# A change to a kernel

A Trainium2 kernel in raw Bass for eight cores. Each change is traced through the code before it is run; then its result is given, and at the end why.

## The inputs

From the reference program:

~~~python
kernel_name = 'mk_dlrm_tower_d1_rec_r8_51d1a9'
~~~

The reference program's inputs, by name, type and shape, before any split over the cores:

~~~text
dense_ctx: float32 [512, 16]
ids: int32 [512, 8]
tbl_0: float32 [1250, 1024]
tbl_1: float32 [1250, 1024]
tbl_2: float32 [1250, 1024]
tbl_3: float32 [1250, 1024]
tbl_4: float32 [12500, 1024]
tbl_5: float32 [1250, 1024]
tbl_6: float32 [1250, 1024]
tbl_7: float32 [1250, 1024]
W_top1: float32 [1040, 512]
b_top1: float32 [512]
W_top2: float32 [512, 256]
b_top2: float32 [256]
W_top3: float32 [256, 1]
L0_rec_Wn1: float32 [1024, 1024]
L0_rec_bn1: float32 [1024]
L0_rec_Wn2: float32 [1024, 1024]
L0_rec_bn2: float32 [1024]
L0_rec_Wa1: float32 [2048, 1024]
L0_rec_ba1: float32 [1024]
L0_rec_Wa2: float32 [1024, 1024]
L0_rec_ba2: float32 [1024]
L0_rec_Wo1: float32 [2048, 1024]
L0_rec_bo1: float32 [1024]
L0_rec_Wo2: float32 [1024, 1024]
L0_rec_bo2: float32 [1024]
L0_rec_not_idx: int32 [2]
L0_rec_and_pairs: int32 [2, 2]
L0_rec_or_pairs: int32 [1, 2]
~~~

## The kernel

This version passes the check below.

~~~python
from contextlib import ExitStack
import concourse.bass as bass
from concourse import mybir
ALU = mybir.AluOpType
ACT = mybir.ActivationFunctionType
AX = mybir.AxisListType
F32 = mybir.dt.float32
F32R = mybir.dt.float32r
I32 = mybir.dt.int32
CORES = 8
P = 128
R = 512 // CORES
H = 1024
KT = H // P
KH = KT // 2
NF = 8
NPAIR = 6
NG = NF // 2
NE = NF + 2
D1, D2, DC = 512, 256, 16
BANK = 512
SQ = 32
HALVES = ((0, KH), (KH, KH))
A2_PARTS = ((0, KH), (4, 2), (6, 2))
QUARTERS = ((0, KH), (KT, KH), (KH, KH), (KT + KH, KH))
def by_rows(layer, parts):
    return [(layer, k, n, c, BANK) for k, n in parts for c in (0, BANK)]
UNITS = (by_rows("n1", HALVES) + by_rows("n2", HALVES) + by_rows("a1", QUARTERS) + by_rows("o1", QUARTERS)
         + by_rows("a2", A2_PARTS)
         + [("o2", k, 2, 0, BANK) for k in (0, 2, 4, 6)]
         + [("o2", 0, KH, BANK, BANK // 2), ("o2", KH, KH, BANK, BANK // 2)]
         + [("t1", 0, 2, 0, D1), ("t1", 2, 2, 0, D1)]
         + [("o2", k, n, BANK + BANK // 2, BANK // 2) for k, n in ((0, 4), (4, 2), (6, 2))]
         + [("t1", 4, 2, 0, D1), ("t1", 6, 1, 0, D1), ("t1", 7, 1, 0, D1), ("t2", 0, 2, 0, D2), ("t2", 2, 2, 0, D2)])
N_UNIT = len(UNITS)
FIRST = {name: [v[0] for v in UNITS].index(name) for name in ("n1", "n2", "a1", "o1", "a2", "o2", "t1", "t2")}
U_N1, U_N2, U_A1, U_O1, U_A2, U_O2, U_T1, U_T2 = FIRST.values()
SPLIT = [u for u in range(N_UNIT) if UNITS[u][0] not in ("t1", "t2")]
U_Z = (U_O2 + 3, U_O2 + 5, SPLIT[-1])
Z_PARTS = ((0, 4), (4, 2), (6, 2))
UNIT = KHUNIT = KH * BANK
RAW_COLUMNS = 9 * UNIT
HI_COLUMNS = 4 * UNIT
IN_FLIGHT = 16
TOP_AT = 20
def split_no(u):
    return SPLIT.index(u)
def unit_columns(u):
    return UNITS[u][2] * UNITS[u][4]
def ring_places(units, columns):
    at, after, head = {}, {}, 0
    for u in units:
        n = unit_columns(u)
        if head + n > columns:
            head = 0
        at[u] = head
        after[u] = max([v + 1 for v in at if v != u and at[v] < head + n and head < at[v] + unit_columns(v)], default=0)
        head += n
    return at, after
RAW_AT, RAW_AFTER = ring_places(range(N_UNIT), RAW_COLUMNS)
HI_AT, HI_AFTER = ring_places(SPLIT, HI_COLUMNS)
B_N1, B_N2, B_A1, B_O1, B_A2, B_O2 = range(6)
SEL_N1, SEL_N2, SEL_A1, SEL_O1, SEL_Z = range(5)
N_SEL = 5
N_BIAS = 6
EK = 2 * N_BIAS
X_W = H
X_TIMES = X_W
X_LESS = X_TIMES + 2 * N_SEL
X_COLS = X_LESS + 1
TOP_K = DC + 1
T_1, T_2, T_IN = 0, D1, D1 + D2
T_COLS = T_IN + R
I_IDS = 0
I_OFFS = I_IDS + NG
I_FIELD = I_OFFS + NG
I_MINE = I_FIELD + NF
I_COLS = I_MINE + 1
C_IDENT, C_SUM = 0, P
C_FIELD_NO = C_SUM + R
C_SECOND = C_FIELD_NO + NF
C_W3 = C_SECOND + 1
C_COLS = C_W3 + D2 // P
WARM_UP = 36
def program(nc, table, ints, consts, extras, top, stream, out):
    V = table.shape[0]
    with ExitStack() as ctx:
        used = [(nc.sbuf_base + 63) // 64 * 64]
        def place(name, shape, dt, at=None):
            size = 4
            for n in shape[1:]:
                size *= n
            if at is None:
                at = used[0]
                used[0] += (size + 31) // 32 * 32
            return nc.alloc_sbuf_tensor_at(name, shape, dt, offset=at)
        def area(size):
            at = used[0]
            used[0] += size
            return at
        at_ring = area(RAW_COLUMNS * 4)
        w_raw = place("w_raw", [P, RAW_COLUMNS], F32, at_ring)
        w_lo = place("w_lo", [P, RAW_COLUMNS], F32R, at_ring)
        w_hi = place("w_hi", [P, HI_COLUMNS], F32R)
        at_x, at_hid = area(2 * H * 4), area(2 * H * 4)
        x = place("x", [P, 2, KT, P], F32R, at_x)
        hid = place("hid", [P, 2, KT, P], F32R, at_hid)
        and1 = [place("and_first", [P, 2, KT, P], F32R, at_x), place("and_second", [P, 2, KT, P], F32R, at_hid)]
        at_rows = [area(H * 4) for _ in range(NG)]
        e_rows = [place(f"e_rows{g}", [P, H], F32, at_rows[g]) for g in range(NG)]
        rest = e_rows[0]
        or1 = place("or1", [P, 2, KT, 2, R], F32R)
        entries = place("entries", [P, KT, NE, R], F32)
        rows_a = place("rows_a", [P, H], F32)
        rows_b = place("rows_b", [P, H], F32, at_rows[2])
        t_rows = place("t_rows", [P, H], F32)
        at_st = area(3 * KT * 2 * R * 4)
        and2 = place("and2", [P, KT, 2, R], F32R, at_st)
        or2 = place("or2", [P, KT, 2, R], F32R, at_st + KT * 2 * R * 4)
        z = place("z", [P, KT, R], F32, at_st + 2 * KT * 2 * R * 4)
        extras_raw = place("extras_raw", [EK, X_COLS], F32, at_st)
        top_sb = place("top_sb", [TOP_K, T_COLS], F32)
        h1 = place("h1", [P, D1 // P, R], F32)
        h2 = place("h2", [P, D2 // P, R], F32)
        ex_hi = place("ex_hi", [EK, X_W], F32R)
        ex = place("ex", [EK, X_W], F32R)
        sel = place("sel", [EK, N_SEL, P], F32R)
        con = place("con", [P, C_COLS], F32)
        y_row = place("y_row", [1, R], F32)
        ints_i = place("ints_i", [P, I_COLS], I32)
        ints_f = place("ints_f", [P, I_COLS], F32)
        e_idx = place("e_idx", [P, NG], I32)
        slot_n0 = place("slot_n0", [P, NPAIR], F32)
        slot_n1 = place("slot_n1", [P, NPAIR], F32)
        slot_in = place("slot_in", [P, NPAIR], F32)
        slot_up = place("slot_up", [P, NPAIR], F32)
        slot_add = place("slot_add", [P, NPAIR], F32)
        slot_no = place("slot_no", [P, NPAIR], F32)
        slot_entry = place("slot_entry", [P, NPAIR], I32)
        slot_is = place("slot_is", [P, NPAIR, NF], F32)
        is_n0 = place("is_n0", [P, NF], F32)
        is_n1 = place("is_n1", [P, NF], F32)
        in_not = place("in_not", [P, NF], F32)
        paired = place("paired", [P, NF], F32)
        unpaired = place("unpaired", [P, NF], F32)
        n_paired = place("n_paired", [P, 1], F32)
        count = place("count", [P, 1], F32)
        inv_count = place("inv_count", [P, 1], F32)
        used_up = place("used_up", [P, NF], F32)
        alone = place("alone", [P, NF], F32)
        w_rest = place("w_rest", [P, NG], F32)
        is_mine = place("is_mine", [P, NF], F32)
        t_pick = place("t_pick", [P, NF], F32)
        t_sum = place("t_sum", [P, 1], F32)
        same = place("same", [P, 1], F32)
        again = place("again", [P, 1], F32)
        t_once = place("t_once", [P, 1], F32)
        w_t = place("w_t", [P, 1], F32)
        nc.sbuf_tensor("fence", [P, used[0] - nc.sbuf_base], mybir.dt.uint8).__enter__()
        acc = [ctx.enter_context(nc.psum_tensor(f"acc{i}", [P, H], F32)) for i in range(2)]
        tps = [ctx.enter_context(nc.psum_tensor(f"tps{i}", [P, KT, P], F32)) for i in range(2)]
        def halved(h):
            return slice(h * KH, (h + 1) * KH)
        sums = [[t[:, h * KH:h * KH + KH // 2, :].rearrange("p k (j b) -> p (k j) b", j=2) for h in range(2)] for t in tps]
        h1_ps = [tps[1][:, f // 2 * KH, f % 2 * R:f % 2 * R + R] for f in range(D1 // P)]
        z_ps = [acc[0][:, 0:BANK], acc[0][:, BANK:BANK + BANK // 2], acc[1][:, 0:BANK // 2]]
        z_tps = [tps[0][:, 0:2, :].rearrange("p k (j b) -> p (k j) b", j=2), tps[0][:, KH, :].rearrange("p (k b) -> p k b", k=2),
                 tps[0][:, 2, :].rearrange("p (k b) -> p k b", k=2)]
        h2_ps = [acc[1][:, BANK + f * R:BANK + f * R + R] for f in range(D2 // P)]
        y_ps = acc[1][0:1, BANK + P:BANK + P + R]
        ident = con[:, C_IDENT:C_IDENT + P]
        half_sum = con[:, C_SUM:C_SUM + R]
        field_no = con[:, C_FIELD_NO:C_FIELD_NO + NF]
        pair_fields = ints_f[:, I_FIELD + 2:I_FIELD + NF]
        n0, n1 = ints_f[:, I_FIELD:I_FIELD + 1], ints_f[:, I_FIELD + 1:I_FIELD + 2]
        def sem(name):
            return ctx.enter_context(nc.semaphore(name))
        ints_in, consts_in, top_in = sem("ints_in"), sem("consts_in"), sem("top_in")
        extras_in = sem("extras_in")
        raw_in = [sem(f"raw_in{i}") for i in range(IN_FLIGHT)]
        hi_set, lo_set, unit_used = sem("hi_set"), sem("lo_set"), sem("unit_used")
        extras_hi, extras_lo = sem("extras_hi"), sem("extras_lo")
        prep, idx_set, entry_set = sem("prep"), sem("idx_set"), sem("entry_set")
        rows_in = [sem(f"rows_in{g}") for g in range(NG)]
        rest_weights, rest_added = sem("rest_weights"), sem("rest_added")
        emb_tp, emb_set, emb_late = sem("emb_tp"), [sem("emb_set0"), sem("emb_set1")], sem("emb_late")
        x_hi, x_lo = sem("x_hi"), sem("x_lo")
        n1_rows, hid_tp, hid_hi, hid_lo = sem("n1_rows"), sem("hid_tp"), sem("hid_hi"), sem("hid_lo")
        n2_rows, t_tp, t_set = sem("n2_rows"), sem("t_tp"), [sem("t_set0"), sem("t_set1")]
        slot_hi, slot_lo = sem("slot_hi"), sem("slot_lo")
        a1_rows, and_tp, and_hi, and_lo = sem("a1_rows"), sem("and_tp"), sem("and_hi"), sem("and_lo")
        o1_rows, or_tp, or_hi, or_lo = sem("o1_rows"), sem("or_tp"), sem("or_hi"), sem("or_lo")
        z_rows, z_tp, z_set = sem("z_rows"), sem("z_tp"), sem("z_set")
        h1_done, h1_set, h2_done, h2_set = sem("h1_done"), sem("h1_set"), sem("h2_done"), sem("h2_set")
        y_done, y_set, stored = sem("y_done"), sem("y_set"), sem("stored")
        HI, LO = 0, 1
        block = ctx.enter_context(nc.Block())
        @block.sync
        def _(sp):
            sp.dma_start(ints_i[:], ints).then_inc(ints_in, 16)
            at = 0
            for u in range(N_UNIT):
                n = unit_columns(u)
                if u in (1, 2):
                    sp.wait_ge(rows_in[u - 1], 16)
                after = max(RAW_AFTER[u], u - IN_FLIGHT + 1)
                if after > 0:
                    sp.wait_ge(unit_used, after)
                sp.dma_start(w_raw[:, RAW_AT[u]:RAW_AT[u] + n],
                             stream[at:at + P * n].rearrange("(p c) -> p c", p=P)).then_inc(raw_in[u % IN_FLIGHT], 16)
                at += P * n
                if u == TOP_AT:
                    sp.dma_start(top_sb[:], top).then_inc(top_in, 16)
            sp.wait_ge(stored, 16)
        @block.gpsimd
        def _(pool):
            pool.wait_ge(idx_set, 1)
            for g in range(NG):
                pool.indirect_dma_start(e_rows[g][:], None, table, bass.IndirectOffsetOnAxis(ap=e_idx[:, g:g + 1], axis=0),
                                        bounds_check=V - 1, oob_is_err=False).then_inc(rows_in[g], 16)
        @block.tensor
        def _(pe):
            def bank(a, b):
                return acc[a][:, b * BANK:(b + 1) * BANK]
            def part_of(x, part, k0):
                return lambda i: x[:, part, k0 + i, :]
            def both_of(x, k0):
                return lambda i: x[:, k0 + i].rearrange("p j b -> p (j b)")
            def hi_pass(u, dst, x_of, stop=False):
                pe.wait_ge(hi_set, split_no(u) + 1)
                _, _, tiles, _, n = UNITS[u]
                for i in range(tiles):
                    ins = pe.matmul(dst, x_of(i), w_hi[:, HI_AT[u] + i * n:HI_AT[u] + (i + 1) * n], start=False, stop=stop and i == tiles - 1)
                return ins
            def lo_pass(u, dst, x_of, stop=False):
                pe.wait_ge(lo_set, split_no(u) + 1)
                _, _, tiles, _, n = UNITS[u]
                for i in range(tiles):
                    ins = pe.matmul(dst, x_of(i), w_lo[:, RAW_AT[u] + i * n:RAW_AT[u] + (i + 1) * n], start=False, stop=stop and i == tiles - 1)
                return ins
            def bias(dst, n, b, kind, start=True):
                pe.matmul(dst, sel[:, kind, :], ex[:, b * BANK:b * BANK + n], start=start, stop=False)
            def transposes(tp, rows, h, done):
                for k in range(h * KH, (h + 1) * KH):
                    ins = pe.transpose(tp[:, k, :], rows[:, k * P:(k + 1) * P], ident)
                ins.then_inc(done, 1)
            def summed_transposes(dst, rows, done):
                for k in range(KH):
                    ins = pe.matmul(dst[:, k, :], rows[:, k * P:(k + 1) * P], half_sum, start=True, stop=True)
                ins.then_inc(done, 1)
            def busy(n):
                for _ in range(n):
                    pe.transpose(tps[1][:, KT - 1, :], ident, ident)
            pe.wait_ge(consts_in, 16)
            busy(WARM_UP)
            for g in range(NG):
                pe.wait_ge(rows_in[g], 16)
                for h in range(2):
                    if g >= 2:
                        pe.wait_ge(emb_set[h], g - 1)
                    transposes(tps[g % 2], e_rows[g], h, emb_tp)
            pe.wait_ge(extras_lo, 1)
            for b in range(2):
                bias(bank(0, b), BANK, b, SEL_N1)
                bias(bank(1, b), BANK, b, SEL_N2)
            for i in range(4):
                u, h, b = U_N1 + i, i // 2, i % 2
                pe.wait_ge(x_hi, 2 * h + 2)
                hi_pass(u, bank(0, b), part_of(x, HI, h * KH))
                lo_pass(u, bank(0, b), part_of(x, HI, h * KH))
                if i == 3:
                    pe.wait_ge(n1_rows, 1)
                    transposes(tps[0], rows_a, 0, hid_tp)
                pe.wait_ge(x_lo, 2 * h + 2)
                hi_pass(u, bank(0, b), part_of(x, LO, h * KH), h == 1).then_inc(unit_used, 1)
            for i in range(4):
                u, h, b = U_N2 + i, i // 2, i % 2
                pe.wait_ge(hid_hi, h + 1)
                hi_pass(u, bank(1, b), part_of(hid, HI, h * KH))
                lo_pass(u, bank(1, b), part_of(hid, HI, h * KH))
                if i == 0:
                    pe.wait_ge(n1_rows, 2)
                    transposes(tps[0], rows_a, 1, hid_tp)
                    for c in range(2):
                        bias(bank(0, c), BANK, c, SEL_A1)
                if i == 3:
                    pe.wait_ge(n2_rows, 1)
                    transposes(tps[1], t_rows, 0, t_tp)
                pe.wait_ge(hid_lo, h + 1)
                hi_pass(u, bank(1, b), part_of(hid, LO, h * KH), h == 1).then_inc(unit_used, 1)
            for i in range(8):
                u, q, b = U_A1 + i, i // 2, i % 2
                xs, k0 = and1[q % 2], q // 2 * KH
                pe.wait_ge(slot_hi, 2 * q + 2)
                hi_pass(u, bank(0, b), part_of(xs, HI, k0))
                lo_pass(u, bank(0, b), part_of(xs, HI, k0))
                if i == 0:
                    pe.wait_ge(n2_rows, 2)
                    transposes(tps[1], t_rows, 1, t_tp)
                pe.wait_ge(slot_lo, 2 * q + 2)
                hi_pass(u, bank(0, b), part_of(xs, LO, k0), q == 3).then_inc(unit_used, 1)
            for b in range(2):
                bias(bank(1, b), BANK, b, SEL_O1)
            for i in range(8):
                u, q, b = U_O1 + i, i // 2, i % 2
                pe.wait_ge(slot_hi, 9 + q % 2)
                pe.wait_ge(slot_lo, 9 + q % 2)
                xs = both_of(or1[:, q % 2], q // 2 * KH)
                hi_pass(u, bank(1, b), xs)
                lo_pass(u, bank(1, b), xs, q == 3).then_inc(unit_used, 1)
                if i in (1, 2):
                    pe.wait_ge(a1_rows, i)
                    summed_transposes(sums[0][i - 1], rows_a[:, (i - 1) * BANK:i * BANK], and_tp)
                if i == 3:
                    for c in range(2):
                        pe.matmul(z_ps[c], sel[:, SEL_Z, :], ex[:, c * BANK:c * BANK + (BANK, BANK // 2)[c]], start=True, stop=False)
                if i == 5:
                    pe.wait_ge(top_in, 16)
                    for h in range(2):
                        pe.wait_ge(t_set[h], 1)
                    for f in range(D1 // P):
                        pe.matmul(h1_ps[f], top_sb[:, T_1 + f * P:T_1 + (f + 1) * P], top_sb[:, T_IN:T_IN + R], start=f % 2 == 0, stop=False)
            for u in range(U_A2, U_O2):
                _, k0, tiles, c0, _ = UNITS[u]
                pe.wait_ge(and_hi, k0 // KH + 1)
                pe.wait_ge(and_lo, k0 // KH + 1)
                xs = both_of(and2, k0)
                if c0 == 0:
                    hi_pass(u, z_ps[0], xs)
                    lo_pass(u, z_ps[0], xs).then_inc(unit_used, 1)
                else:
                    if k0 == 0:
                        pe.wait_ge(o1_rows, 1)
                        pe.matmul(z_ps[2], sel[:, SEL_Z, :], ex[:, BANK + BANK // 2:H], start=True, stop=False)
                    pe.wait_ge(hi_set, split_no(u) + 1)
                    for i in range(2 * tiles):
                        at = HI_AT[u] + i * BANK // 2
                        pe.matmul(z_ps[1 + i % 2], xs(i // 2), w_hi[:, at:at + BANK // 2], start=False, stop=False)
                    pe.wait_ge(lo_set, split_no(u) + 1)
                    for i in range(2 * tiles):
                        at = RAW_AT[u] + i * BANK // 2
                        ins = pe.matmul(z_ps[1 + i % 2], xs(i // 2), w_lo[:, at:at + BANK // 2], start=False, stop=False)
                    ins.then_inc(unit_used, 1)
                if u in (U_A2 + 1, U_A2 + 2):
                    pe.wait_ge(and_lo, 2)
                    pe.wait_ge(o1_rows, u - U_A2)
                    summed_transposes(sums[0][u - U_A2 - 1], rows_b[:, (u - U_A2 - 1) * BANK:(u - U_A2) * BANK], or_tp)
            def o2_unit(u):
                _, k0, tiles, c0, n = UNITS[u]
                pe.wait_ge(or_hi, k0 // KH + 1)
                pe.wait_ge(or_lo, k0 // KH + 1)
                part = 0 if c0 < BANK else 1 if c0 == BANK else 2
                hi_pass(u, z_ps[part], both_of(or2, k0))
                lo_pass(u, z_ps[part], both_of(or2, k0), u in U_Z).then_inc(unit_used, 1)
            def t1_unit(u):
                _, k0, tiles, _, _ = UNITS[u]
                pe.wait_ge(raw_in[u % IN_FLIGHT], 16 * (u // IN_FLIGHT + 1))
                for k in range(k0, k0 + tiles):
                    for f in range(D1 // P):
                        at = (k - k0) * D1 + f * P
                        ins = pe.matmul(h1_ps[f], w_raw[:, RAW_AT[u] + at:RAW_AT[u] + at + P], z[:, k, :], start=False, stop=k == KT - 1 and f % 2 == 1)
                        if k == KT - 1 and f == 1:
                            ins.then_inc(h1_done, 1)
                return ins
            def z_transposes(part):
                k0, tiles = Z_PARTS[part]
                pe.wait_ge(z_rows, part + 1)
                for k in range(tiles):
                    ins = pe.matmul(z_tps[part][:, k, :], rows_a[:, (k0 + k) * P:(k0 + k + 1) * P], half_sum, start=True, stop=True)
                ins.then_inc(z_tp, 1)
            for u in range(U_O2, U_Z[1]):
                o2_unit(u)
            z_transposes(0)
            o2_unit(U_Z[1])
            for f in range(D2 // P):
                pe.matmul(h2_ps[f], top_sb[:, T_2 + f * P:T_2 + (f + 1) * P], top_sb[:, T_IN:T_IN + R], start=f == 0, stop=False)
            pe.wait_ge(z_set, 1)
            t1_unit(U_T1).then_inc(unit_used, 1)
            t1_unit(U_T1 + 1).then_inc(unit_used, 1)
            z_transposes(1)
            for u in range(U_T1 + 2, U_Z[2] + 1):
                o2_unit(u)
            pe.wait_ge(z_set, 2)
            t1_unit(U_Z[2] + 1).then_inc(unit_used, 1)
            z_transposes(2)
            pe.wait_ge(z_set, 3)
            t1_unit(U_T2 - 2).then_inc(unit_used, 1)
            t1_unit(U_T2 - 1).then_inc(h1_done, 1)
            for u in (U_T2, U_T2 + 1):
                pe.wait_ge(raw_in[u % IN_FLIGHT], 16 * (u // IN_FLIGHT + 1))
                pe.wait_ge(h1_set, u - U_T2 + 1)
                for i in range(2):
                    for f in range(D2 // P):
                        at = RAW_AT[u] + i * D2 + f * P
                        ins = pe.matmul(h2_ps[f], w_raw[:, at:at + P], h1[:, 2 * (u - U_T2) + i, :],
                                        start=False, stop=u == N_UNIT - 1 and i == 1 and f == D2 // P - 1)
            ins.then_inc(h2_done, 1)
            pe.wait_ge(h2_set, 1)
            for f in range(D2 // P):
                ins = pe.matmul(y_ps, con[:, C_W3 + f:C_W3 + f + 1], h2[:, f, :], start=f == 0, stop=f == D2 // P - 1)
            ins.then_inc(y_done, 1)
        @block.scalar
        def _(act):
            act.dma_start(con[:], consts).then_inc(consts_in, 16)
            act.dma_start(extras_raw[:], extras).then_inc(extras_in, 16)
            def weights_hi(u):
                act.wait_ge(raw_in[u % IN_FLIGHT], 16 * (u // IN_FLIGHT + 1))
                if HI_AFTER[u] > 0:
                    act.wait_ge(unit_used, HI_AFTER[u])
                n = unit_columns(u)
                act.copy(w_hi[:, HI_AT[u]:HI_AT[u] + n], w_raw[:, RAW_AT[u]:RAW_AT[u] + n]).then_inc(hi_set, 1)
            def read_out(rows, a, b, func, after, ready):
                cols = slice(b * BANK, (b + 1) * BANK)
                act.wait_ge(unit_used, after)
                act.activation(rows[:, cols], acc[a][:, cols], func).then_inc(ready, 1)
            def entry_hi(dst, entry, tiles, ready):
                act.copy(dst, entries[:, tiles, bass.ds(entry, 1), :]).then_inc(ready, 1)
            def halves_of(x):
                return x[:, HI].rearrange("p k (j b) -> p k j b", j=2)
            act.wait_ge(extras_in, 16)
            act.copy(ex_hi[:], extras_raw[:, 0:X_W])
            act.copy(sel[:].rearrange("p s (j b) -> p (s j) b", j=2),
                     extras_raw[:, X_TIMES:X_LESS].unsqueeze(2).broadcast_to([EK, 2 * N_SEL, R])).then_inc(extras_hi, 1)
            weights_hi(0)
            act.wait_ge(ints_in, 16)
            field = [act.value_load(ints_i[0:1, I_FIELD + j:I_FIELD + j + 1], min_val=0, max_val=NF - 1) for j in range(2)]
            act.wait_ge(entry_set, 1)
            slot = [act.value_load(slot_entry[0:1, s:s + 1], min_val=0, max_val=NE - 1) for s in range(NPAIR)]
            for g in range(NG):
                for h in range(2 if g < 2 else 1):
                    act.wait_ge(emb_tp, 2 * g + h + 1)
                    act.copy(entries[:, halved(h), 2 * g:2 * g + 2, :].rearrange("p k j b -> p k (j b)"),
                             tps[g % 2][:, halved(h), :]).then_inc(emb_set[h], 1)
                if g == 0:
                    act.wait_ge(rest_weights, 1)
                    act.activation(rest[:], rest[:], ACT.Copy, scale=w_rest[:, 0:1]).then_inc(rest_added, 1)
            for h in range(2):
                act.wait_ge(emb_set[h], (NG, 2)[h])
                if h == 1:
                    act.wait_ge(emb_late, 2)
                for j in range(2):
                    entry_hi(halves_of(x)[:, halved(h), j:j + 1, :], field[j], halved(h), x_hi)
                weights_hi(1 + h)
            weights_hi(3)
            weights_hi(4)
            read_out(rows_a, 0, 0, ACT.Relu, U_N1 + 3, n1_rows)
            weights_hi(5)
            act.wait_ge(hid_tp, 1)
            act.copy(hid[:, HI, halved(0), :], tps[0][:, halved(0), :]).then_inc(hid_hi, 1)
            read_out(rows_a, 0, 1, ACT.Relu, U_N1 + 4, n1_rows)
            weights_hi(6)
            weights_hi(7)
            act.wait_ge(hid_tp, 2)
            act.copy(hid[:, HI, halved(1), :], tps[0][:, halved(1), :]).then_inc(hid_hi, 1)
            weights_hi(8)
            weights_hi(9)
            read_out(t_rows, 1, 0, ACT.Tanh, U_N2 + 3, n2_rows)
            weights_hi(10)
            act.wait_ge(t_tp, 1)
            act.copy(entries[:, halved(0), NF:NE, :].rearrange("p k j b -> p k (j b)"), tps[1][:, halved(0), :]).then_inc(t_set[0], 1)
            act.wait_ge(t_set[0], 1)
            for j in range(2):
                entry_hi(halves_of(and1[0])[:, halved(0), j:j + 1, :], slot[2 * j], halved(0), slot_hi)
            read_out(t_rows, 1, 1, ACT.Tanh, U_N2 + 4, n2_rows)
            for j in range(2):
                entry_hi(halves_of(and1[1])[:, halved(0), j:j + 1, :], slot[2 * j + 1], halved(0), slot_hi)
            weights_hi(11)
            act.wait_ge(t_set[1], 1)
            for g in range(2):
                for j in range(2):
                    entry_hi(halves_of(and1[g])[:, halved(1), j:j + 1, :], slot[2 * j + g], halved(1), slot_hi)
                weights_hi(12 + g)
            for j in range(2):
                entry_hi(or1[:, j, :, HI:HI + 1, :], slot[4 + j], slice(0, KT), slot_hi)
                weights_hi(14 + j)
            weights_hi(16)
            weights_hi(17)
            for b in range(2):
                read_out(rows_a, 0, b, ACT.Relu, U_A1 + 7 + b, a1_rows)
                weights_hi(18 + b)
            weights_hi(20)
            for h in range(2):
                act.wait_ge(and_tp, h + 1)
                act.copy(and2[:, halved(h), HI, :], sums[0][h]).then_inc(and_hi, 1)
                weights_hi(21 + h)
            for u in range(23, U_A2 + 2):
                weights_hi(u)
            for b in range(2):
                if b == 0:
                    act.wait_ge(rest_added, NG)
                read_out(rows_b, 1, b, ACT.Copy, U_O1 + 7 + b, o1_rows)
                weights_hi(U_A2 + 2 + b)
            weights_hi(U_A2 + 4)
            for h in range(2):
                act.wait_ge(or_tp, h + 1)
                act.activation(or2[:, halved(h), HI, :], sums[0][h], ACT.Relu).then_inc(or_hi, 1)
                weights_hi(U_A2 + 5 + h)
            for u in range(U_O2 + 1, U_T1):
                weights_hi(u)
            def z_copy(part):
                k0, tiles = Z_PARTS[part]
                act.wait_ge(z_tp, part + 1)
                act.copy(z[:, k0:k0 + tiles, :], z_tps[part]).then_inc(z_set, 1)
            z_copy(0)
            for u in range(U_T1 + 2, U_Z[2] + 1):
                weights_hi(u)
            z_copy(1)
            z_copy(2)
            for h in range(2):
                act.wait_ge(h1_done, h + 1)
                act.activation(h1[:, 2 * h:2 * h + 2, :], tps[1][:, h * KH, :].rearrange("p (f b) -> p f b", f=2),
                               ACT.Relu).then_inc(h1_set, 1)
            act.wait_ge(h2_done, 1)
            act.activation(h2[:], acc[1][:, BANK:BANK + P].rearrange("p (f b) -> p f b", f=2), ACT.Relu).then_inc(h2_set, 1)
            act.wait_ge(y_done, 1)
            act.copy(y_row[:], y_ps).then_inc(y_set, 1)
            act.wait_ge(y_set, 1)
            act.dma_start(out.rearrange("b o -> o b"), y_row[:]).then_inc(stored, 16)
        @block.vector
        def _(dve):
            links = [0]
            def link(ins):
                links[0] += 1
                ins.then_inc(prep, 1)
                dve.wait_ge(prep, links[0])
            def weights_lo(u):
                dve.wait_ge(hi_set, split_no(u) + 1)
                n = unit_columns(u)
                dve.tensor_tensor(w_lo[:, RAW_AT[u]:RAW_AT[u] + n], w_raw[:, RAW_AT[u]:RAW_AT[u] + n], w_hi[:, HI_AT[u]:HI_AT[u] + n].bitcast(F32),
                                  ALU.subtract).then_inc(lo_set, 1)
            def entry_lo(dst, hi, entry, tiles, ready):
                dve.tensor_tensor(dst, entries[:, tiles, bass.ds(entry, 1), :], hi.bitcast(F32), ALU.subtract).then_inc(ready, 1)
            def halves_of(x, part):
                return x[:, part].rearrange("p k (j b) -> p k j b", j=2)
            def add_rest(n):
                dve.wait_ge(rest_added, n)
                if n < NG:
                    dve.wait_ge(rows_in[n], 16)
                else:
                    dve.wait_ge(n2_rows, 2)
                rows, w = (e_rows[n], w_rest[:, n:n + 1]) if n < NG else (t_rows, w_t)
                dve.scalar_tensor_tensor(out=rest[:], in0=rows[:], scalar=w[:, 0:1], in1=rest[:],
                                         op0=ALU.mult, op1=ALU.add).then_inc(rest_added, 1)
            dve.wait_ge(ints_in, 16)
            dve.tensor_tensor(e_idx[:], ints_i[:, I_IDS:I_IDS + NG], ints_i[:, I_OFFS:I_OFFS + NG], ALU.add).then_inc(idx_set, 1)
            link(dve.tensor_copy(ints_f[:], ints_i[:]))
            dve.tensor_scalar(slot_n0[:], pair_fields, n0, None, ALU.is_equal)
            dve.tensor_scalar(slot_up[:], pair_fields, -1.0, float(NE - 1), ALU.mult, ALU.add)
            link(dve.tensor_scalar(slot_n1[:], pair_fields, n1, None, ALU.is_equal))
            link(dve.tensor_tensor(slot_in[:], slot_n0[:], slot_n1[:], ALU.max))
            link(dve.tensor_tensor(slot_add[:], slot_in[:], slot_up[:], ALU.mult))
            link(dve.tensor_tensor(slot_add[:], slot_add[:], slot_n0[:], ALU.subtract))
            link(dve.tensor_tensor(slot_no[:], slot_add[:], pair_fields, ALU.add))
            dve.tensor_copy(slot_entry[:], slot_no[:]).then_inc(entry_set, 1)
            dve.wait_ge(consts_in, 16)
            dve.tensor_scalar(is_n0[:], field_no, n0, None, ALU.is_equal)
            dve.tensor_scalar(is_n1[:], field_no, n1, None, ALU.is_equal)
            dve.tensor_tensor(same[:], n0, n1, ALU.is_equal)
            dve.tensor_scalar(is_mine[:], field_no, ints_f[:, I_MINE:I_MINE + 1], None, ALU.is_equal)
            link(dve.tensor_tensor(slot_is[:], pair_fields.unsqueeze(2).broadcast_to([P, NPAIR, NF]),
                                   field_no.unsqueeze(1).broadcast_to([P, NPAIR, NF]), ALU.is_equal))
            dve.tensor_tensor(in_not[:], is_n0[:], is_n1[:], ALU.max)
            dve.scalar_tensor_tensor(out=again[:], in0=same[:], scalar=-1.0, in1=con[:, C_SECOND:C_SECOND + 1], op0=ALU.mult, op1=ALU.mult)
            link(dve.tensor_reduce(paired[:], slot_is[:].rearrange("p s f -> p f s"), AX.X, ALU.max))
            dve.tensor_scalar(unpaired[:], paired[:], -1.0, 1.0, ALU.mult, ALU.add)
            dve.tensor_tensor(used_up[:], paired[:], in_not[:], ALU.max)
            link(dve.tensor_reduce(n_paired[:], paired[:], AX.X, ALU.add))
            dve.tensor_tensor(t_pick[:], is_mine[:], unpaired[:], ALU.mult)
            link(dve.tensor_scalar(count[:], n_paired[:], -1.0, float(NF + NPAIR // 2), ALU.mult, ALU.add))
            dve.tensor_reduce(t_sum[:], t_pick[:], AX.X, ALU.add)
            link(dve.reciprocal(inv_count[:], count[:]))
            dve.scalar_tensor_tensor(out=t_once[:], in0=again[:], scalar=1.0, in1=inv_count[:], op0=ALU.add, op1=ALU.mult)
            link(dve.tensor_scalar(alone[:], used_up[:], 0.0, inv_count[:, 0:1], ALU.is_equal, ALU.mult))
            by_pair = alone[:].rearrange("p (g j) -> p g j", j=2)
            dve.tensor_tensor(w_t[:], t_sum[:], t_once[:], ALU.mult)
            dve.tensor_copy(w_rest[0:R, :], by_pair[0:R, :, 0])
            dve.tensor_copy(w_rest[R:P, :], by_pair[R:P, :, 1]).then_inc(rest_weights, 1)
            dve.wait_ge(rest_weights, 1)
            field = [dve.value_load(ints_i[0:1, I_FIELD + j:I_FIELD + j + 1], min_val=0, max_val=NF - 1) for j in range(2)]
            dve.wait_ge(entry_set, 1)
            slot = [dve.value_load(slot_entry[0:1, s:s + 1], min_val=0, max_val=NE - 1) for s in range(NPAIR)]
            dve.wait_ge(extras_hi, 1)
            dve.scalar_tensor_tensor(out=ex[:], in0=ex_hi[:].bitcast(F32), scalar=extras_raw[:, X_LESS:X_LESS + 1],
                                     in1=extras_raw[:, 0:X_W], op0=ALU.mult, op1=ALU.add).then_inc(extras_lo, 1)
            weights_lo(0)
            add_rest(1)
            for g in range(2, NG):
                dve.wait_ge(emb_tp, 2 * g + 2)
                dve.tensor_copy(entries[:, halved(1), 2 * g:2 * g + 2, :].rearrange("p k j b -> p k (j b)"),
                                tps[g % 2][:, halved(1), :]).then_inc(emb_late, 1)
                if g == 2:
                    add_rest(2)
            for h in range(2):
                dve.wait_ge(emb_set[h], (NG, 2)[h])
                if h == 1:
                    dve.wait_ge(emb_late, 2)
                for j in range(2):
                    dve.wait_ge(x_hi, 2 * h + j + 1)
                    entry_lo(halves_of(x, LO)[:, halved(h), j:j + 1, :], halves_of(x, HI)[:, halved(h), j:j + 1, :],
                             field[j], halved(h), x_lo)
                weights_lo(1 + h)
            weights_lo(3)
            add_rest(3)
            weights_lo(4)
            weights_lo(5)
            dve.wait_ge(hid_hi, 1)
            dve.tensor_tensor(hid[:, LO, halved(0), :], tps[0][:, halved(0), :], hid[:, HI, halved(0), :].bitcast(F32),
                              ALU.subtract).then_inc(hid_lo, 1)
            weights_lo(6)
            weights_lo(7)
            dve.wait_ge(hid_hi, 2)
            dve.tensor_tensor(hid[:, LO, halved(1), :], tps[0][:, halved(1), :], hid[:, HI, halved(1), :].bitcast(F32),
                              ALU.subtract).then_inc(hid_lo, 1)
            weights_lo(8)
            weights_lo(9)
            weights_lo(10)
            def and_lo_part(g, h):
                for j in range(2):
                    dve.wait_ge(slot_hi, 4 * h + 2 * g + j + 1)
                    entry_lo(halves_of(and1[g], LO)[:, halved(h), j:j + 1, :], halves_of(and1[g], HI)[:, halved(h), j:j + 1, :],
                             slot[2 * j + g], halved(h), slot_lo)
            and_lo_part(0, 0)
            and_lo_part(1, 0)
            dve.wait_ge(t_tp, 2)
            dve.tensor_copy(entries[:, halved(1), NF:NE, :].rearrange("p k j b -> p k (j b)"), tps[1][:, halved(1), :]).then_inc(t_set[1], 1)
            dve.wait_ge(t_set[1], 1)
            weights_lo(11)
            for g in range(2):
                and_lo_part(g, 1)
                weights_lo(12 + g)
            for j in range(2):
                dve.wait_ge(slot_hi, 9 + j)
                entry_lo(or1[:, j, :, LO:LO + 1, :], or1[:, j, :, HI:HI + 1, :], slot[4 + j], slice(0, KT), slot_lo)
                weights_lo(14 + j)
            for u in range(16, 20):
                weights_lo(u)
            weights_lo(20)
            for h in range(2):
                dve.wait_ge(and_hi, h + 1)
                dve.tensor_tensor(and2[:, halved(h), LO, :], sums[0][h], and2[:, halved(h), HI, :].bitcast(F32),
                                  ALU.subtract).then_inc(and_lo, 1)
                weights_lo(21 + h)
            add_rest(NG)
            for u in range(23, U_A2 + 5):
                weights_lo(u)
            for h in range(2):
                dve.wait_ge(or_hi, h + 1)
                dve.scalar_tensor_tensor(out=or2[:, halved(h), LO, :], in0=sums[0][h], scalar=0.0,
                                         in1=or2[:, halved(h), HI, :].bitcast(F32), op0=ALU.max, op1=ALU.subtract).then_inc(or_lo, 1)
                weights_lo(U_A2 + 5 + h)
            for u in range(U_O2 + 1, U_Z[1]):
                weights_lo(u)
            def z_read_out(part):
                k0, tiles = Z_PARTS[part]
                cols = slice(k0 * P, (k0 + tiles) * P)
                dve.wait_ge(unit_used, U_Z[part] + 1)
                dve.scalar_tensor_tensor(out=rows_a[:, cols], in0=z_ps[part], scalar=inv_count[:, 0:1], in1=rest[:, cols],
                                         op0=ALU.mult, op1=ALU.add).then_inc(z_rows, 1)
            dve.wait_ge(rest_added, NG + 1)
            z_read_out(0)
            weights_lo(U_Z[1])
            z_read_out(1)
            for u in range(U_T1 + 2, U_Z[2] + 1):
                weights_lo(u)
            z_read_out(2)
def kernel(**inputs):
    import numpy as np
    import concourse.bacc as bacc
    from concourse.bass_utils import run_bass_kernel_spmd
    a = {n: np.asarray(v) for n, v in inputs.items()}
    tables = [a[f"tbl_{f}"] for f in range(NF)]
    offsets = np.cumsum([0] + [t.shape[0] for t in tables[:-1]])
    rec = {n: a["L0_rec_" + n] for n in ("Wn1", "bn1", "Wn2", "bn2", "Wa1", "ba1", "Wa2", "ba2", "Wo1", "bo1", "Wo2", "bo2")}
    fields = np.concatenate([a["L0_rec_not_idx"], a["L0_rec_and_pairs"].reshape(-1), a["L0_rec_or_pairs"].reshape(-1)])
    def by_place(v):
        return np.concatenate([v[:, 0::2], v[:, 1::2]], axis=0)
    second = np.repeat(np.arange(2), R)[:, None]
    consts = np.concatenate([np.eye(P), np.tile(np.eye(R), (2, 1)), np.tile(np.arange(NF), (P, 1)), second,
                             a["W_top3"].reshape(-1, P).T], axis=1).astype(np.float32)
    times = np.zeros((N_BIAS, N_SEL, 2), np.float32)
    for kind, row in ((SEL_N1, B_N1), (SEL_N2, B_N2), (SEL_A1, B_A1)):
        times[row, kind, :] = 1
    for kind, row, n in ((SEL_O1, B_O1, 1), (SEL_Z, B_A2, 2), (SEL_Z, B_O2, 1)):
        times[row, kind, 0] = n
    biases = np.zeros((N_BIAS, H), np.float32)
    for row, b in ((B_N1, rec["bn1"]), (B_N2, rec["bn2"]), (B_A1, rec["ba1"]), (B_O1, rec["bo1"]), (B_A2, rec["ba2"]),
                   (B_O2, rec["bo2"])):
        biases[row] = b
    top = np.zeros((TOP_K, T_IN), np.float32)
    top[:DC, T_1:T_1 + D1], top[DC, T_1:T_1 + D1], top[DC, T_2:T_2 + D2] = a["W_top1"][H:], a["b_top1"], a["b_top2"]
    weights = {"n1": rec["Wn1"], "n2": rec["Wn2"], "a1": rec["Wa1"], "o1": rec["Wo1"], "a2": rec["Wa2"], "o2": rec["Wo2"],
               "t1": a["W_top1"][:H], "t2": a["W_top2"]}
    parts = [weights[name][k * P:(k + n) * P, c:c + m].reshape(n, P, m).transpose(1, 0, 2).reshape(-1) for name, k, n, c, m in UNITS]
    shared = {
        "table": np.concatenate(tables), "consts": consts, "stream": np.concatenate(parts),
        "extras": np.concatenate([np.tile(np.concatenate([biases, times.reshape(N_BIAS, -1)], axis=1), (2, 1)),
                                  np.repeat([0, -1], N_BIAS)[:, None]], axis=1).astype(np.float32),
    }
    in_maps = []
    for c in range(CORES):
        rows = slice(c * R, (c + 1) * R)
        ids = a["ids"][rows]
        in_maps.append({
            **shared,
            "ints": np.concatenate([by_place(ids), by_place(np.tile(offsets, (R, 1))), np.tile(fields, (P, 1)),
                                    np.repeat(fields[:2], R)[:, None]], axis=1).astype(ids.dtype),
            "top": np.concatenate([top, np.concatenate([a["dense_ctx"][rows].T, np.ones((1, R), np.float32)])], axis=1),
        })
    nc = bacc.Bacc("TRN2", target_bir_lowering=False, num_devices=1)
    order = ("table", "ints", "consts", "extras", "top", "stream")
    args = [nc.dram_tensor(n, in_maps[0][n].shape, mybir.dt.from_np(in_maps[0][n].dtype), kind="ExternalInput").ap() for n in order]
    out = nc.dram_tensor("out", (R, 1), F32, kind="ExternalOutput").ap()
    program(nc, *args, out)
    results = run_bass_kernel_spmd(nc, in_maps, core_ids=list(range(CORES))).results
    return np.concatenate([r["out"] for r in results], axis=0)
~~~

## The check

Each version is built for the chip and then run in the instruction-level simulator with its race detector on. The run must end, and the outputs must be finite and agree with the reference within bounds. A version can fail by a data race, a semaphore race, a deadlock, NaN or inf, wrong values, a read of memory that it has not written, or a refusal by the build. The simulator fills memory that was never written with NaN and refuses most reads of bytes that still belong to an earlier tile. The race detector takes semaphore waits and drains, with what follows from them, as order. Queue order serves between TensorE's matmuls and transposes, except in the row-tile case below; on another engine it does not order a compute instruction's write after an earlier compute instruction's read, whatever the distance. It also counts as data races, when nothing orders them, two engines on one PSUM bank and 32-partition quadrant, reads included; two matmuls from different row tiles of one tiling mode into one bank and quadrant; and two Pool instructions in which different Q7 cores both read or both write the same 16 partitions, the cores being counted from each operand's start partition. A wait on an engine's compute instruction covers its earlier compute instructions. Most reads of SBUF or PSUM bytes last written under another tensor's name are refused, padding included.

## Change 1, to the kernel above

~~~diff
--- before.py
+++ after.py
@@ -69,7 +69,7 @@
 X_LESS = X_TIMES + 2 * N_SEL
 X_COLS = X_LESS + 1
 TOP_K = DC + 1
-T_1, T_2, T_IN = 0, D1, D1 + D2
+T_1, T_IN = 0, D1
 T_COLS = T_IN + R
 I_IDS = 0
 I_OFFS = I_IDS + NG
@@ -80,7 +80,8 @@
 C_FIELD_NO = C_SUM + R
 C_SECOND = C_FIELD_NO + NF
 C_W3 = C_SECOND + 1
-C_COLS = C_W3 + D2 // P
+C_B2 = C_W3 + D2 // P
+C_COLS = C_B2 + D2 // P
 WARM_UP = 36
 def program(nc, table, ints, consts, extras, top, stream, out):
     V = table.shape[0]
@@ -372,8 +373,6 @@
                 o2_unit(u)
             z_transposes(0)
             o2_unit(U_Z[1])
-            for f in range(D2 // P):
-                pe.matmul(h2_ps[f], top_sb[:, T_2 + f * P:T_2 + (f + 1) * P], top_sb[:, T_IN:T_IN + R], start=f == 0, stop=False)
             pe.wait_ge(z_set, 1)
             t1_unit(U_T1).then_inc(unit_used, 1)
             t1_unit(U_T1 + 1).then_inc(unit_used, 1)
@@ -393,10 +392,10 @@
                     for f in range(D2 // P):
                         at = RAW_AT[u] + i * D2 + f * P
                         ins = pe.matmul(h2_ps[f], w_raw[:, at:at + P], h1[:, 2 * (u - U_T2) + i, :],
-                                        start=False, stop=u == N_UNIT - 1 and i == 1 and f == D2 // P - 1)
+                                        start=u == U_T2 and i == 0 and f == 0, stop=u == N_UNIT - 1 and i == 1 and f == D2 // P - 1)
             ins.then_inc(h2_done, 1)
-            pe.wait_ge(h2_set, 1)
             for f in range(D2 // P):
+                pe.wait_ge(h2_set, f + 1)
                 ins = pe.matmul(y_ps, con[:, C_W3 + f:C_W3 + f + 1], h2[:, f, :], start=f == 0, stop=f == D2 // P - 1)
             ins.then_inc(y_done, 1)
         @block.scalar
@@ -511,7 +510,8 @@
                 act.activation(h1[:, 2 * h:2 * h + 2, :], tps[1][:, h * KH, :].rearrange("p (f b) -> p f b", f=2),
                                ACT.Relu).then_inc(h1_set, 1)
             act.wait_ge(h2_done, 1)
-            act.activation(h2[:], acc[1][:, BANK:BANK + P].rearrange("p (f b) -> p f b", f=2), ACT.Relu).then_inc(h2_set, 1)
+            for f in range(D2 // P):
+                act.activation(h2[:, f, :], h2_ps[f], ACT.Relu, bias=con[:, C_B2 + f:C_B2 + f + 1]).then_inc(h2_set, 1)
             act.wait_ge(y_done, 1)
             act.copy(y_row[:], y_ps).then_inc(y_set, 1)
             act.wait_ge(y_set, 1)
@@ -634,13 +634,14 @@
                 weights_lo(14 + j)
             for u in range(16, 20):
                 weights_lo(u)
+                if u == 18:
+                    add_rest(NG)
             weights_lo(20)
             for h in range(2):
                 dve.wait_ge(and_hi, h + 1)
                 dve.tensor_tensor(and2[:, halved(h), LO, :], sums[0][h], and2[:, halved(h), HI, :].bitcast(F32),
                                   ALU.subtract).then_inc(and_lo, 1)
                 weights_lo(21 + h)
-            add_rest(NG)
             for u in range(23, U_A2 + 5):
                 weights_lo(u)
             for h in range(2):
@@ -676,7 +677,7 @@
         return np.concatenate([v[:, 0::2], v[:, 1::2]], axis=0)
     second = np.repeat(np.arange(2), R)[:, None]
     consts = np.concatenate([np.eye(P), np.tile(np.eye(R), (2, 1)), np.tile(np.arange(NF), (P, 1)), second,
-                             a["W_top3"].reshape(-1, P).T], axis=1).astype(np.float32)
+                             a["W_top3"].reshape(-1, P).T, a["b_top2"].reshape(-1, P).T], axis=1).astype(np.float32)
     times = np.zeros((N_BIAS, N_SEL, 2), np.float32)
     for kind, row in ((SEL_N1, B_N1), (SEL_N2, B_N2), (SEL_A1, B_A1)):
         times[row, kind, :] = 1
@@ -687,7 +688,7 @@
                    (B_O2, rec["bo2"])):
         biases[row] = b
     top = np.zeros((TOP_K, T_IN), np.float32)
-    top[:DC, T_1:T_1 + D1], top[DC, T_1:T_1 + D1], top[DC, T_2:T_2 + D2] = a["W_top1"][H:], a["b_top1"], a["b_top2"]
+    top[:DC, T_1:T_1 + D1], top[DC, T_1:T_1 + D1] = a["W_top1"][H:], a["b_top1"]
     weights = {"n1": rec["Wn1"], "n2": rec["Wn2"], "a1": rec["Wa1"], "o1": rec["Wo1"], "a2": rec["Wa2"], "o2": rec["Wo2"],
                "t1": a["W_top1"][:H], "t2": a["W_top2"]}
     parts = [weights[name][k * P:(k + n) * P, c:c + m].reshape(n, P, m).transpose(1, 0, 2).reshape(-1) for name, k, n, c, m in UNITS]
~~~

### Trace

1. Hunks in order.
 - `T_1, T_IN = 0, D1`: drops `T_2`. `top_sb` becomes [17, 576] instead of [17, 832].
 - `C_B2` and `C_COLS`: `con` gains two columns, placed after the two `C_W3` columns.
 - Removed: the two bias matmuls into `h2_ps`. They read `top_sb` and wrote `acc[1]`, second bank, with `start=f == 0`.
 - t2 matmuls: `start=u == U_T2 and i == 0 and f == 0`. The single wait `h2_set >= 1` becomes `pe.wait_ge(h2_set, f + 1)` inside the `y_ps` loop.
 - Scalar: one activation over both halves of h2 becomes two. Each reads `h2_ps[f]` with a bias column of `con`, and each increments `h2_set`.
 - Vector: `add_rest(NG)` moves from after the `and_lo` loop to just after `weights_lo(18)`. It touches `rest`, `t_rows`, `w_t` and `rest_added`.
 - Host: `consts` gains `a["b_top2"].reshape(-1, P).T`, and `top` loses its b_top2 entry.

2. Shapes of `top`. The host array is `np.zeros((TOP_K, T_IN))` = [17, 512], joined with [17, 64] to give [17, 576], which equals `T_COLS` = 512 + 64. The h1 matmuls read `T_1 + f * P` up to column 512 and `T_IN:T_IN + R` = 512:576. The two remaining uses of `T_2` (the device loop and the host row) are both deleted, so no undefined name is left. SBUF: `top_sb` shrinks by 1024 bytes per partition and `con` grows by 8, so the total does not grow.

3. Shapes of `con`. `C_IDENT` 0, `C_SUM` 128, `C_FIELD_NO` 192, `C_SECOND` 200, `C_W3` 201, `C_B2` 203, `C_COLS` 205. The host concatenates 128 + 64 + 8 + 1 + 2 + 2 = 205 columns. Column 203 + f, partition p, holds b_top2[f*128 + p], and `h2_ps[f]` row p is output feature f*128 + p, because its stationary operand is columns `f * P` onward of the t2 rows. The values agree.

4. Does Scalar read `con` before its DMA lands? Scalar never waits on `consts_in` itself. It waits `h2_done >= 1`, which is attached to the last t2 matmul on TensorE, and TensorE began with `pe.wait_ge(consts_in, 16)`. The order follows through that chain. The bias is a [128,1] fp32 SBUF operand and the input is fp32 PSUM [128,64], both of which an activation can take.

5. Accumulation of h2 without the bias matmuls. `h2_ps[0]` is `acc[1]` columns 512:576 and `h2_ps[1]` is 576:640, in the second 2 KiB bank of `acc[1]`.
 - First trip (u = `U_T2`, i = 0): f = 0 with `start=True` clears the written bits of the whole bank on all four quadrants. f = 1 without start finds its bits clear and overwrites the old o1 data.
 - i = 1 and the next unit accumulate into both.
 - Last trip (u = `N_UNIT - 1`, i = 1, f = 1) has `stop`.
 This is the PSUM page's idiom in the Trainium skill: the start flag only on the first matmul in that bank and quadrant, with groups on disjoint columns.

6. Who used that bank last before? o1 accumulated there, and Scalar read it in `read_out(rows_b, 1, 1, ...)`, incrementing `o1_rows` to 2. TensorE waits `o1_rows >= 2` at u = `U_A2 + 2`, well before `U_T2`. `z_ps[2]` is `acc[1]` columns 0:256, the first bank. The new starting matmul meets no open reader, and the question closes at the `o1_rows` wait.

7. Were waits lost with the removed block? It carried none. `top_in` is still waited at i == 5 of o1, before the h1 matmuls. The t2 units still wait their `raw_in` and `h1_set` counts.

8. `add_rest(NG)` moved earlier. Its waits are `rest_added >= 4` and `n2_rows >= 2`. The increments before it are Scalar's first (1), then `add_rest(1)`, `add_rest(2)` and `add_rest(3)`, giving 2, 3 and 4, all earlier in the Vector program. `n2_rows` 2 precedes `t_tp` 2, which Vector already waited for before `weights_lo(11)`. No cycle arises.
 Memory: `rest` is `e_rows[0]`, and its last writer is ordered by the wait on count 4. `t_rows` has no writer after Tanh. `w_t` was written before the op that increments `rest_weights`, on which Vector waited. Scalar's `wait_ge(rest_added, NG)` before writing `rows_b` over `e_rows[2]` still covers `add_rest(2)`, since count 4 comes only after it. `z_read_out` waits for 5. The move closes.

9. Now the tail. Scalar runs:
 `act.activation(h2[:, f, :], h2_ps[f], ACT.Relu, bias=...).then_inc(h2_set, 1)` for f = 0 and 1.
 TensorE runs, for f = 0: `pe.wait_ge(h2_set, 1)`, then a matmul into `y_ps` with `start=True`; for f = 1: `pe.wait_ge(h2_set, 2)`, then the second matmul.
 For SBUF this is sound: `h2[:, 0, :]` is written before count 1 and `h2[:, 1, :]` before count 2. The increments come from one engine in order.

10. Is PSUM also safe there? `y_ps = acc[1][0:1, BANK + P:BANK + P + R]` is columns 640:704, partition 0, in the same second bank of `acc[1]` as `h2_ps`. Each acc tensor is 4096 bytes per partition, i.e. two banks, and columns 512:1024 form one of them. Scalar's second activation reads columns 576:640 on partitions 0 to 127, quadrant 0 included. TensorE's first `y_ps` matmul writes quadrant 0 of that bank after `h2_set >= 1` only. Count 1 comes from the first activation and says nothing about the second.

11. Could another wait order that pair? TensorE's next wait, `h2_set >= 2`, stands after the f = 0 matmul. Scalar's wait before the activations is `h2_done >= 1`, which precedes both, and its next one is `y_done >= 1`, after both. So Scalar's activation f = 1 and TensorE's matmul f = 0 have no order in either direction. The earlier version waited for the single activation over both halves before any `y_ps` write. The PSUM page of the Trainium skill says that a TensorE write and a ScalarE read on one bank and quadrant collide even at disjoint columns, and the check counts this pair as a data race.

12. Does the start flag of `y_ps` damage h2 as well? It clears written bits, not data, so values would survive in a sequential reading. The fault is the bank conflict alone.

13. Weighing. Host data, constants, the h2 accumulation and the moved `add_rest(NG)` all close. The missing order between `h2_ps[1]` being read and `y_ps` being written follows from the waits on every schedule, and nothing earlier fails. The forecast is a PSUM bank conflict between ScalarE and TensorE, reported as a data race.

Verdict before the run: it fails with a data race (chance of passing: 4 in 100).

### Result

The version failed with a data race.

~~~text
PsumBankConflict: PSUM bank conflict (core 0): PE WRITE(acc1) and the earlier Activation READ(acc1) both use PSUM bank 3, partitions 0-31, and nothing orders them: the earlier instruction is Activation instruction #86 and engine PE is only synchronized with Activation instructions through #85.
Prior Instruction I-1298 : ACT Activation out=[dt.float32@h2_71_set+64:[[128, 128], [1, 64]]] in=[dt.float32@acc1_set+576:[[1024, 128], [1, 64]], dt.float32@con_75_set+204:[[205, 128], [1, 1]], 1, 0] func=ActivationFunctionType.Relu  update:S[h2_set]++1
Current Instruction I-941 :  PE Matmult wait:S[h2_set]>=1 out=[dt.float32@acc1_set+640:[[1024, 1], [1, 64]]] in=[dt.float32@h2_71_set:[[128, 128], [1, 64]], dt.float32@con_75_set+201:[[205, 128], [1, 1]]] start_tensor_calc=True stop_tensor_calc=False tile_size=(128, 32) tile_position=(0, 0) 
~~~

## Trying a fix

Steps 10 and 11 found this fault. Activation instruction #86 is the f = 1 read of `acc1` from column 576; the PE write at column 640 waits only for `h2_set` >= 1, so it is ordered through #85. The first `y_ps` matmul has to wait for count 2, which one wait before the loop supplies.

~~~diff
--- before.py
+++ after.py
@@ -395,6 +395,6 @@
                                         start=u == U_T2 and i == 0 and f == 0, stop=u == N_UNIT - 1 and i == 1 and f == D2 // P - 1)
             ins.then_inc(h2_done, 1)
+            pe.wait_ge(h2_set, D2 // P)
             for f in range(D2 // P):
-                pe.wait_ge(h2_set, f + 1)
                 ins = pe.matmul(y_ps, con[:, C_W3 + f:C_W3 + f + 1], h2[:, f, :], start=f == 0, stop=f == D2 // P - 1)
             ins.then_inc(y_done, 1)
~~~

With `h2_set` >= 2 before either `y_ps` matmul, both activations have finished reading the bank, and both halves of `h2` are written. Scalar reaches count 2 after `h2_done` alone, so no cycle arises. `y_done` still orders the final copy. The remaining risk is a fault that the first message hid, in the moved `add_rest(NG)` or the bias columns; steps 3, 5 and 8 give counts and shapes that agree. Chance of passing: 93 in 100.

The patched version passed the check.

The pass confirms that with `pe.wait_ge(h2_set, D2 // P)` the pair has an order; the patched version was not run on a chip. The patch cures the fault and keeps both biased activations, but gives up the overlap of the first `y_ps` matmul with the second activation. "has to wait for count 2" is too strong: `y_ps` could instead lie in the first bank of `acc[0]`, whose reader `z_rows` already orders. No run tested the moved `add_rest(NG)` alone.

## Why change 1 failed

The deciding rule comes from the check and from the PSUM page of the Trainium skill: two engines on one bank and quadrant need an order, even at disjoint columns and when one only reads. Before the change, a single activation read both halves before `h2_set` reached 1, so `pe.wait_ge(h2_set, 1)` covered it. A run on a chip could go wrong: when such accesses overlap, that page gives a `PSUM_COLLISION` error and wrong read data. This was not run on a chip.

The trace in hindsight. The forecast was right. Step 10 decided it, by setting the second activation's read and the first `y_ps` write in one bank with only count 1 between them; step 11 ruled out any other wait. The patched version keeps the bias columns, the `start` flag on the first t2 matmul and the moved `add_rest(NG)`, and its pass agrees with steps 3, 4, 5 and 8. Step 12 also holds: the flag clears bits and leaves h2 data in place. No step relied on an omitted line.

To carry over. When one PSUM read is split so that another engine may start after its first part, check that each access the other engine makes to the bank and quadrant of the later parts, even at disjoint columns, waits for those parts.
